# A change to a kernel

A Trainium2 kernel in raw Bass. Each change is traced through the code before it is run; then its result is given, and at the end why.

## The inputs

From the reference program:

~~~python
kernel_name = 'mk_gnn_resnorm_d4_gnn_r32_d0b686'
~~~

The reference program's inputs, by name, type and shape:

~~~text
x: float32 [3125, 256]
src: int32 [50000]
dst: int32 [50000]
edge_attr_3: float32 [50000, 3]
edge_weight: float32 [50000]
L0_gnn_weight: float32 [512, 256]
L0_gnn_bias: float32 [256]
L1_gnn_W: float32 [256, 256]
L1_gnn_a_src: float32 [8, 32]
L1_gnn_a_dst: float32 [8, 32]
L1_gnn_edge_W: float32 [256, 3]
L1_gnn_edge_b: float32 [256]
L1_gnn_bias: float32 [256]
L2_gnn_W_gcn: float32 [256, 64]
L2_gnn_b_gcn: float32 [64]
L2_gnn_g0: float32 [64]
L2_gnn_beta0: float32 [64]
L2_gnn_W1: float32 [64, 256]
L2_gnn_a_src1: float32 [4, 64]
L2_gnn_a_dst1: float32 [4, 64]
L2_gnn_b1: float32 [256]
L2_gnn_g1: float32 [256]
L2_gnn_beta1: float32 [256]
L2_gnn_W2: float32 [256, 256]
L2_gnn_a_src2: float32 [4, 64]
L2_gnn_a_dst2: float32 [4, 64]
L2_gnn_b2: float32 [256]
L2_gnn_g2: float32 [256]
L2_gnn_beta2: float32 [256]
L3_gnn_l0_w1: float32 [256, 256]
L3_gnn_l0_b1: float32 [256]
L3_gnn_l0_g1: float32 [256]
L3_gnn_l0_be1: float32 [256]
L3_gnn_l0_w2: float32 [256, 256]
L3_gnn_l0_b2: float32 [256]
L3_gnn_l0_g2: float32 [256]
L3_gnn_l0_be2: float32 [256]
L3_gnn_l1_w1: float32 [256, 256]
L3_gnn_l1_b1: float32 [256]
L3_gnn_l1_g1: float32 [256]
L3_gnn_l1_be1: float32 [256]
L3_gnn_l1_w2: float32 [256, 256]
L3_gnn_l1_b2: float32 [256]
L3_gnn_l1_g2: float32 [256]
L3_gnn_l1_be2: float32 [256]
L3_gnn_l2_w1: float32 [256, 256]
L3_gnn_l2_b1: float32 [256]
L3_gnn_l2_g1: float32 [256]
L3_gnn_l2_be1: float32 [256]
L3_gnn_l2_w2: float32 [256, 256]
L3_gnn_l2_b2: float32 [256]
~~~

## The kernel

This version passes the check below. Parts that the changes do not touch are left out, as marked.

~~~python
from contextlib import ExitStack
import concourse.bass as bass
from concourse import mybir
P = 128
N = 3125
NT = 25
NP = NT * P
E = 50000
ET = 392
EB, EQ = 4, 98
S = ET + NT - 1
SB, SQ = 4, 104
UN, HU = 16, 8
RS = 96
RING = [0, 1, 2, 3, 4, 7]
CW = 512
NC = 7
# ... lines 18 to 21 left out
CT = 4
HOLD, GRP = 8, 5
NG = NT // GRP
# ... lines 25 to 29 left out
D = 256
GW = 272
DC = D // P
BIG = 1.0e30
# ... lines 34 to 43 left out
NODE_CHUNKS = [(c * 512, min(512, NP - c * 512)) for c in range((NP + 511) // 512)]
# ... lines 45 to 57 left out
def build(nc, a):
    with ExitStack() as ctx:
# ... lines 60 to 67 left out
        cols = shared_sb[:, UN * GW:UN * GW + 2 * NP].rearrange("p (c n) -> p c n", c=2)
# ... lines 69 to 71 left out
        accum = sb("accum", [P, NT, GW])
# ... lines 73 to 82 left out
        alpha = score_sb[:, NT * GW:NT * GW + S * 8].rearrange("p (s h) -> p s h", s=S)
        peak = score_sb[:, NT * GW + S * 8:NT * GW + 2 * S * 8].rearrange("p (s h) -> p s h", s=S)
# ... lines 85 to 96 left out
        reset_f = sb("reset_f", [SQ, SB, P])
        reset_r = sb("reset_r", [SQ, SB, P])
        with_first = sb("with_first", [SQ, SB, P])
        with_last = sb("with_last", [SQ, SB, P])
        carry_ok = sb("carry_ok", [8, S + 1])
        through_f = sb("through_f", [8, S])
        through_r = sb("through_r", [8, S])
# ... lines 104 to 106 left out
        ident = sb("ident", [P, P])
        before = sb("before", [P, P])
# ... lines 109 to 111 left out
        small = sb("small", [P, NT, 8])
        deg = sb("deg", [P, NT, 2])
        weights = sb("weights", [P, 4, GW])
# ... lines 115 to 120 left out
        bnsc = sb("bnsc", [P, 2, 4])
        attr_w = sb("attr_w", [AK, D])
        attr_wb = sb("attr_wb", [AK, D], BF16)
        carry_c = sb("carry_c", [SQ, SB, 8])
# ... lines 125 to 130 left out
        flat_p = score_sb[:, NT * GW + S * 8:NT * GW + 2 * S * 8]
        mixed = flat_p[:, 0:2 * QU * 8 * MIX].rearrange("p (r u w) -> p r u w", r=2, u=QU * 8)
        apart = flat_p[:, 2176:2176 + 2 * QU * P].rearrange("p (h e) -> p h e", h=2)
# ... lines 134 to 140 stand in the diff
        src_b = flat_a[:, 0:152].bitcast(BF16)[:, 0:3 * 4 * NT].rearrange("p (m h t) -> p m h t", m=3, h=4)
        dst_b = flat_a[:, 152:152 + NT * 12].bitcast(BF16).rearrange("p (t m h) -> p t m h", t=NT, m=3)
        src_b8 = flat_a[:, 6400:6400 + 3 * 8 * NT // 2].bitcast(BF16).rearrange("p (m n) -> p m n", m=3)
# ... lines 144 to 155 left out
        ew_g = flat_a[0:SQ, 1024:1536].rearrange("p (b e) -> p b e", b=SB)
        srow_i = flat_c[0:SQ, 2048:2560].rearrange("p (b e) -> p b e", b=SB).bitcast(I32)
        attr_g = flat_c[0:SQ, 2560:4608].rearrange("p (b e) -> p b e", b=SB)
        attr_b = flat_a[0:SQ, 3072:3072 + SB * 6 * P].bitcast(BF16).rearrange("p (b m e) -> p b m e", b=SB, m=3)
# ... lines 160 to 167 stand in the diff
        same_f, same_r = [v[:, :, :].rearrange("p b e -> p (b e)") for v in (reset_f, reset_r)]
        neigh_t = flat_a[:, 0:NT * D].rearrange("p (t c n) -> p t c n", t=NT, c=DC)
        l0 = resid[:, :, :].rearrange("p t d -> p (t d)")
        wide0 = flat_a[:, 2048:2560].bitcast(BF16).rearrange("p (h e) -> p h e", h=2)
# ... lines 172 to 217 left out
        ps = ctx.enter_context(nc.psum_tensor("ps", [P, 8, 512], F32))
# ... lines 219 to 240 left out
        step_mm = sem("step_mm")
# ... lines 242 to 248 left out
        adj_in = [sem(f"adj_in{r}") for r in range(HOLD)]
# ... lines 250 to 252 left out
        def by_layer(name, *counts):
            return [(f"{name}{k}", c) for k, c in enumerate(counts)]
# ... lines 255 to 258 left out
        gin = [(n, 2 * len(NODE_CHUNKS)) for n in ("gin_mm1_0", "gin_mm2_0", "gin_mm1_1", "gin_mm2_1", "gin_mm1_2")]
        norms = [(n, 1) for n in ("gcn", "gat1", "gat2", "gin0a", "gin0b", "gin1a", "gin1b", "gin2a")]
        rooted = [("ln0", NG), ("deg", 1), ("ln1", NG)] + [(n, 1) for n in ("bn_gcn", "bn_gat1", "bn_gat2")] + [("ln2", NC)] + [(n, 1) for n in ("bn_gin0a", "bn_gin0b",
                                   "bn_gin1a", "bn_gin1b", "bn_gin2a")] + [("ln3", NG)]
# ... lines 263 to 271 stand in the diff
                  [(f"{n}{k}", c) for k in (1, 2) for n, c in (("gat_in", NC), ("self_sub", 1), ("gat_out", NG))] + [("elu2", NC)],
                  [("weighted1", 2), ("self_w1", 1), ("weighted2", 2), ("self_w2", 1)], [("apart", S // QU), ("gaps", 3 * (S // HU))], [("x1_back", 16), ("x2_back", 16)], [("step_mask", EB), ("te", 1), ("adj_rows", 1), ("adj_ev", 1), ("keys", 1), ("attr_split", 1), ("pre", 1)], [("te_ps", 1), ("adj_tp", 1), ("steps_ps", 1), ("early_one", 1)],
# ... lines 274 to 279 left out
        for group in shared:
            base, signal = 0, sem("s_" + group[0][0])
# ... lines 282 to 284 left out
        def done(name):
            if name not in stage:
                stage[name] = (sem("s_" + name), 0)
            return stage[name][0]
        def count(name, n):
            return done(name), stage[name][1] + n
# ... lines 291 to 321 left out
        def _(sp):
# ... lines 323 to 365 left out
            for g in range(NG):
# ... lines 367 to 371 left out
                for k in range(NACC):
                    into = flat_a[:, g * GRP * D:(g + 1) * GRP * D] if k == 0 else group_in[g][k - 1]
# ... lines 374 to 441 left out
            def ring_in(into, lap, first, last):
                for j in range(first, last):
                    at = lap * NC * GRP + j
                    n, g = (j % 2, j // 2) if into == "gin" and j < 2 * GRP else (j // GRP, j % GRP)
                    if at >= HOLD:
                        sp.wait_ge(adj_used, at - HOLD + 1)
                    put(ring[into][:, at % HOLD, :, :].rearrange("p c w -> p (c w)"), adj_view[SEQ[n], g], adj_in[at % HOLD])
            def own_rows(k):
                sp.wait_ge(step_mm, RS + k * S + (LAPS - 1) * RS + 3 * HU)
# ... lines 451 to 453 left out
            put(weights[:, 2:4, 0:64], a["L2_gnn_W_gcn"].rearrange("(c p) n -> p c n", p=P), done("ld_gcn"))
            for u in range(NACC):
                sp.wait_ge(moved[u], counts_at[u])
            sp.wait_ge(step_mm, RS + (LAPS - 1) * RS + 3 * HU)
# ... lines 458 to 468 stand in the diff
            own_rows(1)
            score_rows(2)
            own_rows(2)
            sp.wait_ge(step_mm, RS + 2 * S + (LAPS - 1) * RS + 6 * HU)
            put(resid[:, :, :], t_resid.rearrange("(t p) d -> p t d", p=P), done("x2_back"))
            for l in range(3):
                if l == 0:
                    sp.wait_ge(*count("gat_out2", NG))
# ... lines 477 to 479 left out
                else:
                    sp.wait_ge(*count(f"gin_mm2_{l - 1}", 2 * len(NODE_CHUNKS)))
# ... lines 482 to 492 left out
        def _(pool):
# ... lines 494 to 541 left out
            def gathers(g, tab, w, ready, n):
# ... lines 543 to 552 left out
                def into(i, h, first=False):
# ... lines 554 to 583 left out
        def _(pe):
# ... lines 585 to 591 left out
            def tiles_of(first, n):
                pe.load(tn_regs[0:n], tn_i[0:1, bass.ds(first, n)])
                return [pe.snap(r, min_val=0, max_val=NT - 1) for r in tn_regs[0:n]]
# ... lines 595 to 667 left out
            def first_layer_nodes():
# ... lines 669 to 674 left out
                for g in range(NG + 2):
# ... lines 676 to 683 left out
                    if g >= 2:
# ... lines 685 to 689 left out
                        for t in now:
                            pe.wait_ge(*count("node_turn_ev", turn_at["l1", t] + 1))
# ... lines 692 to 704 stand in the diff
                pe.load(tn_regs, tn_i[0:1, bass.ds(first, UN)])
                return [pe.snap(r, min_val=0, max_val=NT - 1) for r in tn_regs]
            def look_up(k, H):
# ... lines 708 to 753 left out
                else:
                    with pe.Fori(0, S // UN // 2) as i:
# ... lines 756 to 786 stand in the diff
                    for b in range(SB):
                        mm = pe.transpose(ps[0:SQ, h, b * P:(b + 1) * P], alpha[:, b * SQ:(b + 1) * SQ, h], ident[:, :])
                    mm.then_inc(done(f"al_t{k}"), 1)
                pe.wait_ge(*count(f"scan_f{k}", 4))
                for b in range(SB):
                    mm = pe.transpose(ps[0:4, 4, b * SQ:(b + 1) * SQ], run_f[:, :, b * P + P - 1], ident[0:SQ, 0:SQ])
                mm.then_inc(done(f"ends{k}"), 1)
                pe.wait_ge(*count(f"scan_r{k}", 4))
                for b in range(SB):
                    mm = pe.transpose(ps[0:4, 7, b * SQ:(b + 1) * SQ], run_max[:, :, b * P], ident[0:SQ, 0:SQ])
                mm.then_inc(done(f"ends{k}"), 1)
                for way, into in enumerate((into_f, into_r)):
                    pe.wait_ge(*count(f"carried{k}", way + 1))
                    for b in range(SB):
                        mm = pe.transpose(ps[0:SQ, 5 + way, b * 8:b * 8 + 4], into[0:4, b * SQ:(b + 1) * SQ], ident[0:4, 0:4])
                    mm.then_inc(done(f"carry_t{k}"), 1)
                for b in range(SB):
                    pe.wait_ge(*count(f"segs_done{k}", b + 1))
# ... lines 805 to 850 left out
            def gin_sum(l, turned):
# ... lines 852 to 893 left out
                for i in range(3, NC):
                    main(i)
                    fold(i - 1)
# ... lines 897 to 909 stand in the diff
            for k in (1, 2):
                pe.wait_ge(*count(f"ld_gat{k}", 16))
                pe.wait_ge(*count(f"folded{k}", 1))
                node_rows(f"gat{k}", (0,) if k == 1 else (2, 3), 64 if k == 1 else P, GW, lambda t: count(f"gat_in{k}", t // CT + 1))
# ... lines 914 to 919 left out
            pe.wait_ge(*count("norm2", NC))
            for l in range(3):
                def turned(t):
                    for u in range(0, CT) if t == 0 else range(t + CT - 1, min(t + CT, NT)):
                        pe.wait_ge(*count(f"gin_h{l - 1}", u // CT + 1))
                        if u >= CT:
                            pe.wait_ge(*count(f"rest_gin{l}", u - CT + 1))
                        for c in range(DC):
                            mm = pe.transpose(ps[:, 4 + u % 4, c * P:c * P + P], accum_t[:, c, u * P:(u + 1) * P], ident[:, :])
                        mm.then_inc(done(f"gint{l - 1}_tp"), 1)
# ... lines 930 to 950 left out
        def _(act):
# ... lines 952 to 996 left out
            def turned(name, p, c, dst, bank=0, tiles=range(NT)):
                for t in tiles:
                    act.wait_ge(*count(name + "_tp", t + 1))
                    act.activation(dst[0:p, 0:c, t * P:(t + 1) * P], ps[0:p, bank + t % 4, 0:c * P].rearrange("p (c n) -> p c n", c=c),
                                   ACT.Copy).then_inc(done(name + "_ev"), 1)
            def root(name):
                act.wait_ge(*count("var_" + name, 1))
                src, dst = roots[name]
                act.activation(dst, src, ACT.Sqrt).then_inc(done("std_" + name), 1)
            def rows_out(name, w, scale=None, tiles=range(NT)):
                for t in tiles:
                    act.wait_ge(*count(name + "_mm", t + 1))
                    act.activation(hrows[:, t, 0:w], ps[:, 4 + t % 4, 0:w], ACT.Copy,
                                   scale=1.0 if scale is None else scale(t)).then_inc(done(name + "_ev"), 1)
# ... lines 1011 to 1030 left out
            def first_indices(g):
                if g > 0:
                    act.wait_ge(step_mm, RS + S * g)
                for h in range(RS // HU):
                    index(g, 0, h)
            def one_hot(g, i, h):
# ... lines 1037 to 1042 left out
                act.activation(onehot[:, pair, :], onehot[:, pair, :], ACT.Relu, bias=ones[:, 0:1], scale=-1.0).then_inc(oh_ready, 1)
            def edge_weights(g, i, h):
                now = bass.ds(RS * i + HU * h, HU)
                now_w = ps[:, 5 + h % 2, 0:HU * 8].rearrange("p (u c) -> p u c", u=HU)
                act.activation(now_w, alpha[:, now, :], ACT.Copy)
                act.activation(around[g][place(g, i, h)][:, :, D:D + 8], alpha[:, now, :], ACT.Copy).then_inc(w_ready, 1)
            def first_one_hots(g):
# ... lines 1050 to 1060 stand in the diff
                act.memzero(flat_a[:, 6080:NT * GW])
                act.wait_ge(*count(f"scan_r{k}", 4))
                act.wait_ge(*count(f"ends{k}", 1))
                act.memzero(flat_a[:, 0:2048])
                act.wait_ge(*count(f"carry_t{k}", 2))
                act.memzero(flat_a[:, 4352:6080])
                act.wait_ge(*count(f"alpha_sub{k}", 1))
                act.activation(alpha[:, 0:SQ, 0:4], alpha[:, 0:SQ, 0:4], ACT.Exp).then_inc(done(f"exp{k}"), 1)
# ... lines 1069 to 1072 left out
                act.wait_ge(*count(f"alpha_sub{k}", 2))
                act.activation(alpha[:, SQ:S, 0:4], alpha[:, SQ:S, 0:4], ACT.Exp).then_inc(done(f"exp{k}"), 1)
                act.wait_ge(*count(f"weighted{k}", 2))
            def prepare(g):
                lap = RS // HU
                def after(i, h, to_index=None):
# ... lines 1079 to 1081 left out
                    edge_weights(g, *at)
                    act.wait_ge(step_mm, RS + S * g + RS * i + HU * h + HU)
# ... lines 1084 to 1093 stand in the diff
                for h in range(lap):
                    tail = h - place(g, LAPS, 0)
# ... lines 1096 to 1098 left out
            def keep_rows(ready, n):
                act.wait_ge(*count(ready, n))
                act.dma_start(t_resid.rearrange("(t p) d -> p t d", p=P), resid[:, :, :]).then_inc(done("kept"), 16)
            def split(name, n, src, p0, rest, p1, ready, ahead=None):
                for t in range(n + 1):
                    if ahead is not None:
                        ahead(t)
                    if t < n:
                        act.wait_ge(*ready(t))
                        act.activation(p0(t), src(t), ACT.Copy).then_inc(done("p0_" + name), 1)
# ... lines 1109 to 1120 stand in the diff
                act.activation(dst, ps[:, n % 4, 0:D].rearrange("p (c n) -> p c n", c=DC), ACT.Copy).then_inc(done("node_turn_ev"), 1)
            def first_layer_nodes():
                for g in range(NG + 2):
# ... lines 1124 to 1126 left out
                    if 1 <= g <= NG:
                        now = slice(GRP * (g - 1), GRP * g)
                        act.wait_ge(*count("var_ln0", g))
                        act.activation(small[:, now, 1], small[:, now, 0], ACT.Sqrt).then_inc(done("std_ln0"), 1)
                    if g >= 2:
# ... lines 1132 to 1138 left out
                        for t in now:
                            n = product_at["l1", t]
                            act.wait_ge(*count("node_mm", n + 1))
                            act.activation(hrows[:, t, 0:GW], ps[:, 4 + n % 4, 0:GW], ACT.Copy).then_inc(done("l1_ev"), 1)
            def normalise(k, n, now):
                act.wait_ge(*count(f"ln{k}", n))
                for t in now:
                    last = act.activation(resid[:, t, :], resid[:, t, :], ACT.Identity, bias=small[:, t, 3:4], scale=small[:, t, 2:3])
                last.then_inc(done(f"norm{k}"), 1)
# ... lines 1148 to 1151 left out
            put_table(0)
            first_indices(0)
# ... lines 1154 to 1178 stand in the diff
                  lambda g: count("carry_ev_gcn", 1))
# ... lines 1180 to 1188 stand in the diff
                    last = act.activation(cols[:, c, n0:n0 + w], cols[:, c, n0:n0 + w], ACT.Identity, bias=bnsc[:, c, 3:4], scale=bnsc[:, c, 0:1])
                last.then_inc(done(f"elu_x{k}"), 1)
            def raised(k, j):
                n0, w = NODE_CHUNKS[j]
# ... lines 1193 to 1200 stand in the diff
                act.wait_ge(*count("kept", 32))
                gat_weights(k)
                prepare(k)
                act.wait_ge(*count(f"self_sub{k}", 1))
                act.activation(small[:, :, 0:4], small[:, :, 0:4], ACT.Exp).then_inc(done(f"self_w{k}"), 1)
# ... lines 1206 to 1226 left out
            def biased(name, dst, bias):
                n = 0
                for n0, w in NODE_CHUNKS:
                    for m in range(DC):
                        act.wait_ge(*count(name, n + 1))
                        act.activation(dst[:, m, n0:n0 + w], ps[:, 4 + n % 4, 0:w], ACT.Identity,
                                       bias=vec(bias, m)).then_inc(done(name + "_ev"), 1)
                        n += 1
            def relu_scaled(name, buf, ready, j):
                n0, w = NODE_CHUNKS[j]
# ... lines 1237 to 1270 left out
        def _(dve):
            chain = [0]
            def link(ins):
                chain[0] += 1
                ins.then_inc(dv, 1)
                dve.wait_ge(dv, chain[0])
# ... lines 1277 to 1432 left out
            def spread(k, now):
                for t in now:
                    last = dve.bn_stats(stats[:, t, 0:6], resid[:, t, :])
                link(last)
                for t in now:
                    last = dve.bn_aggr(mv[:, t, :], stats[:, t, 0:6])
                link(last)
                at = slice(now[0], now[-1] + 1)
                dve.tensor_scalar(small[:, at, 0], mv[:, at, 1], LN_EPS, None, ALU.add).then_inc(done(f"var_ln{k}"), 1)
# ... lines 1442 to 1446 left out
            group = lambda g: range(GRP * g, GRP * g + GRP)
# ... lines 1448 to 1462 left out
            def node_scores(k, H, name):
# ... lines 1464 to 1472 left out
                else:
                    src = node_s[:, :, 0:4].rearrange("p t h -> p h t")
# ... lines 1475 to 1484 left out
            def edge_scores(k, H):
# ... lines 1486 to 1501 left out
                def of_edges(i, q):
# ... lines 1503 to 1518 left out
                    dve.tensor_reduce(alpha[:, now, :], by_head, AX.X, ALU.add).then_inc(done("sc_dv"), 1)
# ... lines 1520 to 1531 left out
                            of_nodes(2 * i + q // 4, q % 4)
# ... lines 1533 to 1577 stand in the diff
                for h in range(4):
                    dve.wait_ge(*count(f"al_t{k}", h + 1))
                    dve.tensor_tensor_scan(run_f[:, h, :], same_f, ps[0:SQ, h, 0:SB * P], -BIG, ALU.add, ALU.max).then_inc(done(f"scan_f{k}"), 1)
# ... lines 1581 to 1594 stand in the diff
                dve.wait_ge(*count(f"scan_r{k}", 4))
                dve.wait_ge(*count(f"carry_t{k}", 1))
                link(dve.tensor_copy(carry_c[:, :, 0:4], ps[0:SQ, 5, 0:8 * SB].rearrange("p (b h) -> p b h", b=SB)[:, :, 0:4]))
# ... lines 1598 to 1601 left out
                dve.wait_ge(*count(f"carry_t{k}", 2))
                link(dve.tensor_copy(carry_c[:, :, 4:8], ps[0:SQ, 6, 0:8 * SB].rearrange("p (b h) -> p b h", b=SB)[:, :, 0:4]))
                for b in range(SB):
                    for h in range(4):
                        last = joined(1, with_last, b, h)
                    last.then_inc(done(f"segs_done{k}"), 1)
                near, far = slice(0, SQ), slice(SQ, S)
                run_of = ps[:, 0:4, 0:S].rearrange("p h s -> p s h")
                dve.wait_ge(*count(f"peak_t{k}", SB))
                link(dve.tensor_tensor(peak[:, near, 0:4], run_of[:, near, :], peak[:, near, 4:8], ALU.max))
                dve.tensor_tensor(alpha[:, near, 0:4], alpha[:, near, 0:4], peak[:, near, 0:4], ALU.subtract).then_inc(done(f"alpha_sub{k}"), 1)
# ... lines 1613 to 1617 left out
            def far_weights(k):
                far = slice(SQ, S)
                dve.wait_ge(*count(f"exp{k}", 2))
                dve.tensor_tensor(alpha[:, far, 4:8], alpha[:, far, 0:4], peak[:, far, 0:4], ALU.mult).then_inc(done(f"weighted{k}"), 1)
            def add_up(g, w, H):
                def prepare(i, h):
# ... lines 1624 to 1630 left out
                    dve.tensor_tensor(v, v, now_w[:, :, 0:H].unsqueeze(3).to_broadcast([P, HU, H, D // H]), ALU.mult).then_inc(msg_ready, 1)
                def add(i, h):
                    step = RS * i + HU * h
                    dve.load(tn_regs, tn_i[0:1, bass.ds(step, HU)])
                    for u in range(HU):
                        at = dve.snap(tn_regs[u], min_val=0, max_val=NT - 1)
                        dve.wait_ge(step_mm, S * g + step + u + RS + 1)
                        dve.wait_ge(step_acc, S * g + step + u + len(RING))
                        bank = ps[:, RING[(HU * h + u) % len(RING)], 0:w]
                        to = accum[:, bass.ds(at, 1), 0:w]
                        dve.tensor_tensor(to, to, bank.unsqueeze(1), ALU.add).then_inc(step_acc, 1)
                lap = RS // HU
# ... lines 1643 to 1648 stand in the diff
                        add(i, h)
                for h in range(lap):
# ... lines 1651 to 1657 left out
            def split(name, n, src, p0, rest, p1, p2):
                for t in range(n + 1):
                    if t < n:
                        dve.wait_ge(*count("p0_" + name, t + 1))
                        dve.tensor_tensor(rest(t), src(t), p0(t), ALU.subtract).then_inc(done("rest_" + name), 1)
                    if t > 0:
                        dve.wait_ge(*count("p1_" + name, t))
                        dve.tensor_tensor(p2(t - 1), rest(t - 1), p1(t - 1), ALU.subtract).then_inc(done("split_" + name), 1)
# ... lines 1666 to 1719 left out
            for g in range(NG):
                now = span(group(g))
                dve.wait_ge(*count("node_turn", turn_at["l1", group(g)[-1]] + 1))
                dve.tensor_tensor(resid[:, now, :], resid[:, now, :], row("L1_gnn_bias").unsqueeze(1).to_broadcast([P, GRP, D]), ALU.add
# ... lines 1724 to 1730 stand in the diff
            dve.wait_ge(*count("kept", 16))
            dve.wait_ge(*count("early_one", 1))
# ... lines 1733 to 1740 left out
            dve.reciprocal(deg[:, :, 1], deg[:, :, 1]).then_inc(done("dinv"), 1)
            dve.wait_ge(*count("x1_back", 16))
            for g in range(NG + 1):
                if g < NG:
                    now = span(group(g))
# ... lines 1746 to 1754 stand in the diff
            dve.wait_ge(adj_used, GRP)
            dve.tensor_reduce(c_gcn, ps[:, 0:2, 0:192].rearrange("p v (m d) -> p v d m", m=3), AX.X, ALU.add).then_inc(done("carry_ev_gcn"), 1)
# ... lines 1757 to 1775 left out
            for k in (1, 2):
# ... lines 1777 to 1804 left out
                def below(j):
                    n0, w = NODE_CHUNKS[j]
                    dve.wait_ge(*count(f"elu_x{k}", j + 1))
                    dve.tensor_scalar(accum_t[:, :, n0:n0 + w], cols[:, :, n0:n0 + w], -1.0, None, ALU.min).then_inc(done(f"elu_neg{k}"), 1)
                def joined(j):
                    n0, w = NODE_CHUNKS[j]
                    dve.wait_ge(*count(f"elu_exp{k}", j + 1))
                    dve.scalar_tensor_tensor(cols[:, :, n0:n0 + w], cols[:, :, n0:n0 + w], -1.0, accum_t[:, :, n0:n0 + w], ALU.max, ALU.add
                                             ).then_inc(done("gat_in2" if k == 1 else "elu2"), 1)
# ... lines 1814 to 1861 left out
def kernel(**inputs):
# ... lines 1863 to 1867 left out
    def tiles(x, fill, n):
# ... lines 1869 to 1871 left out
    src, dst = v["src"].astype(np.int32), v["dst"].astype(np.int32)
# ... lines 1873 to 1903 left out
~~~

## The check

Each version is built for the chip and then run in the instruction-level simulator with its race detector on. The run must end, and the outputs must be finite and agree with the reference within bounds. A version can fail by a data race, a semaphore race, a deadlock, NaN or inf, wrong values, a read of memory that it has not written, or a refusal by the build. The simulator fills memory that was never written with NaN and refuses most reads of bytes that still belong to an earlier tile.

## Change 1, to the kernel above

~~~diff
--- before.py
+++ after.py
@@ -134,7 +134,6 @@
         hot_t = flat_o[:, 0:2 * QU * P].rearrange("p (h e) -> p h e", h=2)
         hot_k = flat_s[:, 1024:1024 + 2 * QU * P].bitcast(BF16).rearrange("p (h n e) -> p h n e", h=2, n=2)
         enc = accum[:, 0:16, 0:D]
-        segs = accum[0:SQ, :, :].rearrange("p t w -> p (t w)")[:, 0:8 * SB * P].rearrange("p (h b e) -> p h b e", h=8, b=SB)
         flat_a = accum[:, :, :].rearrange("p t w -> p (t w)")
         flat_h = score_sb[:, 0:NT * GW]
         wide = flat_a[:, 16 * GW:16 * GW + UN * P].bitcast(BF16).rearrange("p (q n e) -> p q n e", q=UN // QU, n=2)
@@ -160,8 +159,8 @@
         mask_t = flat_c[0:EQ, 4608:4608 + EB * S].rearrange("p (b s) -> p b s", b=EB)
         tmp = flat_a[:, 0:2048]
         first_keys, last_keys = flat_o[0:8, 1024:1024 + S], flat_o[0:8, 1440:1440 + S]
-        carry, carry2 = flat_a[0:8, 4352:4352 + S + 2], flat_a[0:8, 4800:4800 + S]
         edge_keys = flat_c[0:SQ, 6272:6272 + 2 * SB * 8].rearrange("p (n b e) -> p n b e", n=2, b=SB)
+        run_8 = flat_a[0:SQ, 0:8 * SB * P].rearrange("p (h e) -> p h e", h=8)
         run_f, run_max = [flat_a[0:SQ, j * 2048:(j + 1) * 2048].rearrange("p (h e) -> p h e", h=4) for j in range(2)]
         carried_f, carried_r = flat_a[0:8, 4352:4352 + S + 2], flat_a[0:8, 5216:5216 + S + 2]
         into_f, into_r = flat_a[0:8, 4800:4800 + S], flat_a[0:8, 5664:5664 + S]
@@ -263,9 +262,9 @@
         shared = [runs("_tp", *turns), runs("_ev", *turns), runs("_mm", *products), runs("_ev", *products),
                   gin, runs("_ev", *gin), [("var_" + n, c) for n, c in rooted], [("std_" + n, c) for n, c in rooted],
                   [("bnsc_" + n, c) for n, c in norms],
-                  by_layer("al_t", 8, 4, 4), by_layer("scan_f", 8, 4, 4), by_layer("scan_r", 8, 4, 4), by_layer("peak_t", 8, 4, 4),
-                  by_layer("peak_ev", 8, 1, 1), by_layer("ends", 2, 2, 2), by_layer("carried", 2, 2, 2), by_layer("carry_t", 2, 2, 2),
-                  by_layer("segs_done", 1, 4, 4), by_layer("lrelu", 1, 1, 1), by_layer("alpha_sub", 1, 2, 2), by_layer("exp", 1, 2, 2),
+                  by_layer("al_t", 8, 4, 4), by_layer("scan_f", 8, 4, 4), by_layer("scan_r", 8, 4, 4), by_layer("peak_t", 4, 4, 4),
+                  [(f"peak_ev{k}", 1) for k in (1, 2)], by_layer("ends", 2, 2, 2), by_layer("carried", 2, 2, 2), by_layer("carry_t", 2, 2, 2),
+                  by_layer("segs_done", 4, 4, 4), by_layer("lrelu", 1, 1, 1), by_layer("alpha_sub", 2, 2, 2), by_layer("exp", 3, 2, 2),
                   by_layer("scores", 1, 1, 1), by_layer("ln", NG, NG, NC, NG), by_layer("gin_z", NC, NC, NC), by_layer("gin_h", NC, NC), by_layer("norm", NG, NG, NC, NG),
                   [(f"elu_neg{k}", NC) for k in (1, 2)], [(f"elu_exp{k}", NC) for k in (1, 2)], [(f"elu_x{k}", NC) for k in (1, 2)],
                   [(f"elu_bias{k}", 1) for k in (1, 2)],
@@ -458,11 +457,11 @@
             put(resid[:, :, :], t_resid.rearrange("(t p) d -> p t d", p=P), done("x1_back"))
             for u in range(NACC):
                 sp.wait_ge(gath[u], counts_at[NACC + u] + 16 * GU * (S // (NACC * GU)))
-            sp.wait_ge(*count("norm1", 1))
-            ring_in("gcn", 0, 0, 3)
+            sp.wait_ge(step_mm, RS + S)
+            ring_in("gcn", 0, 0, HOLD)
             sp.wait_ge(*count("gcn_ev", NT))
             put(weights[0:64, 0, 0:D], a["L2_gnn_W1"], done("ld_gat1"))
-            ring_in("gcn", 0, 3, NC * GRP)
+            ring_in("gcn", 0, HOLD, NC * GRP)
             score_rows(1)
             sp.wait_ge(*count("gcn_mm", NT))
             put(weights[:, 2:4, 0:D], a["L2_gnn_W2"].rearrange("(c p) n -> p c n", p=P), done("ld_gat2"))
@@ -692,13 +691,13 @@
                             product("l1", t, [(cols[:, c, t * P:(t + 1) * P], weights[:, c, 0:GW]) for c in range(DC)])
                 pe.wait_ge(*count("l1_ev", NT))
             first_layer_nodes()
-            def node_rows(name, chunks, p, w, ready, tiles=range(NT)):
+            def node_rows(name, chunks, p, w, ready, tiles=range(NT), src=lambda j, t: cols[:, j, t * P:(t + 1) * P]):
                 for t in tiles:
                     pe.wait_ge(*ready(t))
                     if t >= 4:
                         pe.wait_ge(*count(name + "_ev", t - 3))
                     for j, c in enumerate(chunks):
-                        mm = pe.matmul(ps[:, 4 + t % 4, 0:w], cols[0:p, j, t * P:(t + 1) * P], weights[0:p, c, 0:w],
+                        mm = pe.matmul(ps[:, 4 + t % 4, 0:w], src(j, t)[0:p], weights[0:p, c, 0:w],
                                        start=(j == 0), stop=(j == len(chunks) - 1))
                     mm.then_inc(done(name + "_mm"), 1)
             def tiles_at(first):
@@ -756,31 +755,33 @@
                         for half in range(2):
                             sixteen_steps(2 * i + half, half)
                 pe.wait_ge(*count("dst_used", 4 * (S // UN) * (k + 1) + 2))
-            def max_segments(k, H):
-                pe.wait_ge(*count(f"lrelu{k}", 1))
-                for h in range(H):
+            def max_of_layer1_runs():
+                pe.wait_ge(*count("lrelu0", 1))
+                for h in range(8):
                     if h >= 4:
-                        pe.wait_ge(*count(f"scan_f{k}", h - 3))
+                        pe.wait_ge(*count("scan_f0", h - 3))
                     for b in range(SB):
                         mm = pe.transpose(ps[0:SQ, h % 4, b * P:(b + 1) * P], alpha[:, b * SQ:(b + 1) * SQ, h], ident[:, :])
-                    mm.then_inc(done(f"al_t{k}"), 1)
-                for way, at in (("f", P - 1), ("r", 0)):
-                    pe.wait_ge(*count(f"scan_{way}{k}", H))
+                    mm.then_inc(done("al_t0"), 1)
+                pe.wait_ge(*count("scan_f0", 8))
+                for b in range(SB):
+                    mm = pe.transpose(ps[0:8, 4, b * SQ:(b + 1) * SQ], run_8[:, :, b * P + P - 1], ident[0:SQ, 0:SQ])
+                mm.then_inc(done("ends0"), 1)
+                pe.wait_ge(*count("scan_r0", 8))
+                for b in range(SB):
+                    mm = pe.transpose(ps[0:8, 7, b * SQ:(b + 1) * SQ], run_8[:, :, b * P], ident[0:SQ, 0:SQ])
+                mm.then_inc(done("ends0"), 1)
+                for way, into in enumerate((into_f, into_r)):
+                    pe.wait_ge(*count("carried0", way + 1))
                     for b in range(SB):
-                        mm = pe.transpose(ps[0:H, 4, b * SQ:(b + 1) * SQ], segs[:, 0:H, b, at], ident[0:SQ, 0:SQ])
-                    mm.then_inc(done(f"ends{k}"), 1)
-                    pe.wait_ge(*count(f"carried{k}", 1 if way == "f" else 2))
-                    for b in range(SB):
-                        mm = pe.transpose(ps[0:SQ, 5, b * 8:b * 8 + H], carry2[0:H, b * SQ:(b + 1) * SQ], ident[0:H, 0:H])
-                    mm.then_inc(done(f"carry_t{k}"), 1)
-                pe.wait_ge(*count(f"segs_done{k}", 1))
-                for h in range(H):
-                    if h >= 4:
-                        pe.wait_ge(*count(f"peak_ev{k}", h - 3))
-                    for b in range(SB):
-                        mm = pe.transpose(ps[:, h % 4, b * SQ:(b + 1) * SQ], segs[:, h, b, :], ident[0:SQ, 0:SQ])
-                    mm.then_inc(done(f"peak_t{k}"), 1)
-                pe.wait_ge(*count(f"peak_ev{k}", H))
+                        mm = pe.transpose(ps[0:SQ, 5 + way, b * 8:b * 8 + 8], into[:, b * SQ:(b + 1) * SQ], ident[0:8, 0:8])
+                    mm.then_inc(done("carry_t0"), 1)
+                for b in range(SB):
+                    pe.wait_ge(*count("segs_done0", b + 1))
+                    for h in range(8):
+                        mm = pe.transpose(ps[:, h, b * SQ:(b + 1) * SQ], run_8[:, h, b * P:(b + 1) * P], ident[0:SQ, 0:SQ])
+                    mm.then_inc(done("peak_t0"), 1)
+                pe.wait_ge(*count("alpha_sub0", 2))
             def max_of_runs(k):
                 pe.wait_ge(*count(f"lrelu{k}", 1))
                 for h in range(4):
@@ -897,13 +898,13 @@
                 fold(NC - 1)
             pe.wait_ge(*count("ld_attrw", 16))
             look_up(0, 8)
-            max_segments(0, 8)
+            max_of_layer1_runs()
             add_up(0, D + 9)
             pe.wait_ge(*count("ld_gcn", 16))
             for g in range(NG):
                 now = range(GRP * g, GRP * g + GRP)
                 turn("x2", D, lambda t, c: resid[:, t, c * P:c * P + P], 0, lambda t: count("norm1", t // GRP + 1), now)
-                node_rows("gcn", (2, 3), P, 64, lambda t: count("x2_ev", t + 1), now)
+                node_rows("gcn", (2, 3), P, 64, lambda t: count("x2_ev", t + 1), now, lambda j, t: neigh_t[:, t, j, :])
             pe.wait_ge(*count("gcn_ev", NT))
             gcn_sum()
             turn("gcnt", 64, lambda t, c: accum[:, t, 0:64], 4, lambda t: count("gcn_out", max(NC - 1, SEQ.index(t // CT) + 1)))
@@ -1050,11 +1051,23 @@
                 act.wait_ge(*count("dst_mm", 4 * (S // UN) * (g + 1) + 2))
                 for h in range(2):
                     one_hot(g, 0, h)
-            def clear_sums(k, H):
-                act.wait_ge(*count(f"lrelu{k}", 1))
+            def layer1_weights():
+                act.wait_ge(*count("lrelu0", 1))
                 act.wait_ge(*count("adj_zero", 16 * NT))
-                act.memzero(flat_a[:, H * SB * P:4352])
-                act.memzero(flat_a[:, 5216:NT * GW])
+                act.memzero(flat_a[:, 4096:4352])
+                act.memzero(flat_a[:, 6080:NT * GW])
+                act.wait_ge(*count("carry_t0", 2))
+                act.memzero(flat_a[:, 4352:6080])
+                act.wait_ge(*count("kept", 16))
+                act.wait_ge(*count("alpha_sub0", 1))
+                act.activation(alpha[:, 0:SQ, :], alpha[:, 0:SQ, :], ACT.Exp).then_inc(done("exp0"), 1)
+                act.wait_ge(*count("exp0", 1))
+                for h in range(2):
+                    edge_weights(0, 0, h)
+                act.memzero(flat_a[:, 2048:4096]).then_inc(done("exp0"), 1)
+                act.wait_ge(*count("alpha_sub0", 2))
+                act.activation(alpha[:, SQ:S, :], alpha[:, SQ:S, :], ACT.Exp).then_inc(done("exp0"), 1)
+                act.wait_ge(*count("exp0", 3))
             def gat_weights(k):
                 act.wait_ge(*count(f"lrelu{k}", 1))
                 act.memzero(flat_a[:, 4096:4352])
@@ -1084,10 +1097,6 @@
                     one_hot(g, *at)
                     if to_index is not None:
                         index(g, *to_index)
-                if g == 0:
-                    act.wait_ge(*count("kept", 16))
-                    for h in range(2):
-                        edge_weights(0, 0, h)
                 with act.Fori(0, LAPS - 1) as i:
                     for h in range(lap):
                         after(i, h, (i + 1, h))
@@ -1109,12 +1118,6 @@
                     if t > 0:
                         act.wait_ge(*count("rest_" + name, t))
                         act.activation(p1(t - 1), rest(t - 1), ACT.Copy).then_inc(done("p1_" + name), 1)
-            def weights_of(k, H):
-                for h in range(H):
-                    act.wait_ge(*count(f"peak_t{k}", h + 1))
-                    act.activation(peak[:, :, h], ps[:, h % 4, 0:S], ACT.Copy).then_inc(done(f"peak_ev{k}"), 1)
-                act.wait_ge(*count(f"alpha_sub{k}", 1))
-                act.activation(alpha[:, :, 0:H], alpha[:, :, 0:H], ACT.Exp).then_inc(done(f"exp{k}"), 1)
             def turned_tile(kind, t, dst):
                 n = turn_at[kind, t]
                 act.wait_ge(*count("node_turn", n + 1))
@@ -1154,25 +1157,27 @@
             keep_rows("l1_biased", NG)
             encoded()
             first_one_hots(0)
-            clear_sums(0, 8)
-            weights_of(0, 8)
-            act.wait_ge(*count("exp0", 1))
+            layer1_weights()
             prepare(0)
             root("deg")
-            for g in range(NG + 1):
-                if g < NG:
-                    now = slice(GRP * g, GRP * g + GRP)
-                    act.wait_ge(*count("var_ln1", g + 1))
-                    act.activation(small[:, now, 1], small[:, now, 0], ACT.Sqrt).then_inc(done("std_ln1"), 1)
-                if g == 0:
-                    act.wait_ge(*count("dinv", 1))
-                if g > 0:
-                    now = range(GRP * g - GRP, GRP * g)
-                    normalise(1, g, now)
-                    turned("x2", P, 2, cols, tiles=now)
-                    rows_out("gcn", 64, lambda t: deg[:, t, 1:2], now)
+            five = lambda g: slice(GRP * g, GRP * g + GRP)
+            tiles_of = lambda g: range(GRP * g, GRP * g + GRP)
+            def rooted_five(g):
+                act.wait_ge(*count("var_ln1", g + 1))
+                act.activation(small[:, five(g), 1], small[:, five(g), 0], ACT.Sqrt).then_inc(done("std_ln1"), 1)
+            rooted_five(0)
+            act.wait_ge(*count("dinv", 1))
+            normalise(1, 1, tiles_of(0))
+            for g in range(NG):
+                if g + 1 < NG:
+                    rooted_five(g + 1)
+                for t in tiles_of(g):
+                    act.wait_ge(*count("x2_tp", t + 1))
+                    act.activation(neigh_t[:, t, :, :], ps[:, t % 4, 0:D].rearrange("p (c n) -> p c n", c=DC), ACT.Copy).then_inc(done("x2_ev"), 1)
+                if g + 1 < NG:
+                    normalise(1, g + 2, tiles_of(g + 1))
+                rows_out("gcn", 64, lambda t: deg[:, t, 1:2], tiles_of(g))
             keep_rows("norm1", NG)
-            five = lambda g: slice(GRP * g, GRP * g + GRP)
             split("gcn", 5, lambda g: hrows[:, five(g), 0:64], lambda g: h_gcn[:, five(g), 0, :], lambda g: rest_gcn[:, five(g), :],
                   lambda g: h_gcn[:, five(g), 1, :], lambda g: count("gcn_ev", GRP * (g + 1)))
             split("cgcn", 1, lambda g: c_gcn[0:EQ, 1, :], lambda g: cb_gcn[:, 0, :], lambda g: crest_gcn, lambda g: cb_gcn[:, 1, :],
@@ -1180,9 +1185,13 @@
             turned("gcnt", 64, 1, cols, 4)
             root("bn_gcn")
             act.wait_ge(*count("bnsc_gcn", 1))
-            for n0, w in NODE_CHUNKS:
-                act.activation(cols[0:64, 0, n0:n0 + w], cols[0:64, 0, n0:n0 + w], ACT.Identity, bias=bnsc[0:64, 0, 1:2],
-                               scale=bnsc[0:64, 0, 0:1]).then_inc(done("gat_in1"), 1)
+            for j in range(NC + 1):
+                if j < NC:
+                    n0, w = NODE_CHUNKS[j]
+                    act.activation(cols[0:64, 0, n0:n0 + w], cols[0:64, 0, n0:n0 + w], ACT.Identity, bias=bnsc[0:64, 0, 1:2],
+                                   scale=bnsc[0:64, 0, 0:1]).then_inc(done("gat_in1"), 1)
+                if j > 0:
+                    rows_out("gat1", GW, tiles=range(CT * j - CT, min(CT * j, NT)))
             def shifted(k, j):
                 n0, w = NODE_CHUNKS[j]
                 for c in range(DC):
@@ -1193,8 +1202,6 @@
                 act.wait_ge(*count(f"elu_neg{k}", j + 1))
                 act.activation(accum_t[:, :, n0:n0 + w], accum_t[:, :, n0:n0 + w], ACT.Exp, bias=ones[:, 0:1]).then_inc(done(f"elu_exp{k}"), 1)
             for k in (1, 2):
-                if k == 1:
-                    rows_out("gat1", GW)
                 put_table(k)
                 first_indices(k)
                 first_one_hots(k)
@@ -1533,45 +1540,46 @@
                 dve.wait_ge(*count("src_used", 4 * (S // UN) * (k + 1) + 2))
                 dve.wait_ge(*count("dst_used", 4 * (S // UN) * (k + 1) + 2))
                 dve.wait_ge(*count("sc_dv", 2 + S // QU * (k + 1)))
-            def softmax(k, H):
-                al = alpha[:, :, 0:H]
-                dve.scalar_tensor_tensor(al, al, 0.2, al, ALU.mult, ALU.max).then_inc(done(f"lrelu{k}"), 1)
-                dve.wait_ge(*count(f"lrelu{k}", 1))
-                for h in range(H):
-                    dve.wait_ge(*count(f"al_t{k}", h + 1))
-                    for b in range(SB):
-                        last = dve.tensor_tensor_scan(segs[:, h, b, :], reset_f[:, b, :], ps[0:SQ, h % 4, b * P:(b + 1) * P], -BIG, ALU.add, ALU.max)
-                    last.then_inc(done(f"scan_f{k}"), 1)
-                dve.wait_ge(*count(f"scan_f{k}", H))
-                for way in (0, 1):
-                    dve.wait_ge(*count(f"ends{k}", way + 1))
-                    if way == 0:
-                        link(dve.memset(carry[:, 0:1], -BIG))
-                        link(dve.tensor_tensor_scan(carry[0:H, 1:S + 1], through_f[0:H, :], ps[0:H, 4, 0:S], -BIG, ALU.add, ALU.max))
-                        dve.tensor_tensor(carry2[0:H, :], carry[0:H, 0:S], carry_ok[0:H, 0:S], ALU.add).then_inc(done(f"carried{k}"), 1)
-                    else:
-                        link(dve.memset(carry[:, S:S + 1], -BIG))
-                        link(dve.tensor_tensor_scan(carry[0:H, S - 1::-1], through_r[0:H, ::-1], ps[0:H, 4, S - 1::-1], -BIG, ALU.add, ALU.max))
-                        dve.tensor_tensor(carry2[0:H, :], carry[0:H, 1:S + 1], carry_ok[0:H, 1:S + 1], ALU.add).then_inc(done(f"carried{k}"), 1)
-                    dve.wait_ge(*count(f"carry_t{k}", way + 1))
-                    link(dve.tensor_copy(carry_c[:, :, 0:H], ps[0:SQ, 5, 0:8 * SB].rearrange("p (b h) -> p b h", b=SB)[:, :, 0:H]))
-                    same = with_first if way == 0 else with_last
-                    for h in range(H):
-                        for b in range(SB):
-                            last = dve.scalar_tensor_tensor(segs[:, h, b, :], same[:, b, :], carry_c[:, b, h:h + 1], segs[:, h, b, :], ALU.add, ALU.max)
-                    if way == 1:
-                        last.then_inc(done(f"segs_done{k}"), 1)
-                        break
-                    link(last)
-                    for h in range(H):
-                        for b in range(SB):
-                            last = dve.tensor_tensor_scan(segs[:, h, b, ::-1], reset_r[:, b, ::-1], segs[:, h, b, ::-1], -BIG, ALU.add, ALU.max)
-                    last.then_inc(done(f"scan_r{k}"), H)
-                    dve.wait_ge(*count(f"scan_r{k}", H))
-                dve.wait_ge(*count(f"peak_ev{k}", H))
-                dve.tensor_tensor(al, al, peak[:, :, 0:H], ALU.subtract).then_inc(done(f"alpha_sub{k}"), 1)
-                link(dve.memset(flat_a[:, 0:H * SB * P], 0.0))
-                link(dve.memset(flat_a[:, 4352:5216], 0.0))
+            def carries_of(k, H):
+                dve.memset(carried_f[:, 0:1], -BIG)
+                link(dve.memset(carried_r[:, S:S + 1], -BIG))
+                dve.wait_ge(*count(f"ends{k}", 1))
+                link(dve.tensor_tensor_scan(carried_f[0:H, 1:S + 1], through_f[0:H, :], ps[0:H, 4, 0:S], -BIG, ALU.add, ALU.max))
+                dve.tensor_tensor(into_f[0:H, :], carried_f[0:H, 0:S], carry_ok[0:H, 0:S], ALU.add).then_inc(done(f"carried{k}"), 1)
+                dve.wait_ge(*count(f"ends{k}", 2))
+                link(dve.tensor_tensor_scan(carried_r[0:H, S - 1::-1], through_r[0:H, ::-1], ps[0:H, 7, S - 1::-1], -BIG, ALU.add, ALU.max))
+                dve.tensor_tensor(into_r[0:H, :], carried_r[0:H, 1:S + 1], carry_ok[0:H, 1:S + 1], ALU.add).then_inc(done(f"carried{k}"), 1)
+            def layer1_softmax():
+                dve.scalar_tensor_tensor(alpha[:, :, :], alpha[:, :, :], 0.2, alpha[:, :, :], ALU.mult, ALU.max).then_inc(done("lrelu0"), 1)
+                for h in range(8):
+                    dve.wait_ge(*count("al_t0", h + 1))
+                    dve.tensor_tensor_scan(run_8[:, h, :], same_f, ps[0:SQ, h % 4, 0:SB * P], -BIG, ALU.add, ALU.max).then_inc(done("scan_f0"), 1)
+                dve.wait_ge(*count("scan_f0", 8))
+                dve.wait_ge(*count("ends0", 1))
+                for h in range(8):
+                    dve.tensor_tensor_scan(run_8[:, h, ::-1], same_r[:, ::-1], run_8[:, h, ::-1], -BIG, ALU.add, ALU.max).then_inc(done("scan_r0"), 1)
+                carries_of(0, 8)
+                def joined(same, b, h, carry):
+                    return dve.scalar_tensor_tensor(run_8[:, h, b * P:(b + 1) * P], same[:, b, :], carry, run_8[:, h, b * P:(b + 1) * P], ALU.add, ALU.max)
+                def carries_in(way):
+                    dve.wait_ge(*count("carry_t0", way + 1))
+                    link(dve.tensor_copy(carry_c[:, :, :], ps[0:SQ, 5 + way, 0:8 * SB].rearrange("p (b h) -> p b h", b=SB)))
+                dve.wait_ge(*count("scan_r0", 8))
+                carries_in(0)
+                for b in range(SB):
+                    for h in range(8):
+                        last = joined(with_first, b, h, carry_c[:, b, h:h + 1])
+                link(last)
+                carries_in(1)
+                for b in range(SB):
+                    for h in range(8):
+                        last = joined(with_last, b, h, carry_c[:, b, h:h + 1])
+                    last.then_inc(done("segs_done0"), 1)
+                near, far = slice(0, SQ), slice(SQ, S)
+                run_of = ps[:, 0:8, 0:S].rearrange("p h s -> p s h")
+                dve.wait_ge(*count("peak_t0", SB))
+                dve.tensor_tensor(alpha[:, near, :], alpha[:, near, :], run_of[:, near, :], ALU.subtract).then_inc(done("alpha_sub0"), 1)
+                dve.tensor_tensor(alpha[:, far, :], alpha[:, far, :], run_of[:, far, :], ALU.subtract).then_inc(done("alpha_sub0"), 1)
             def gat_softmax(k):
                 al = alpha[:, :, 0:4]
                 dve.scalar_tensor_tensor(al, al, 0.2, al, ALU.mult, ALU.max).then_inc(done(f"lrelu{k}"), 1)
@@ -1581,14 +1589,7 @@
                 for h in range(4):
                     dve.wait_ge(*count(f"scan_f{k}", h + 1))
                     dve.tensor_tensor_scan(run_max[:, h, ::-1], same_r[:, ::-1], run_f[:, h, ::-1], -BIG, ALU.add, ALU.max).then_inc(done(f"scan_r{k}"), 1)
-                dve.memset(carried_f[:, 0:1], -BIG)
-                link(dve.memset(carried_r[:, S:S + 1], -BIG))
-                dve.wait_ge(*count(f"ends{k}", 1))
-                link(dve.tensor_tensor_scan(carried_f[0:4, 1:S + 1], through_f[0:4, :], ps[0:4, 4, 0:S], -BIG, ALU.add, ALU.max))
-                dve.tensor_tensor(into_f[0:4, :], carried_f[0:4, 0:S], carry_ok[0:4, 0:S], ALU.add).then_inc(done(f"carried{k}"), 1)
-                dve.wait_ge(*count(f"ends{k}", 2))
-                link(dve.tensor_tensor_scan(carried_r[0:4, S - 1::-1], through_r[0:4, ::-1], ps[0:4, 7, S - 1::-1], -BIG, ALU.add, ALU.max))
-                dve.tensor_tensor(into_r[0:4, :], carried_r[0:4, 1:S + 1], carry_ok[0:4, 1:S + 1], ALU.add).then_inc(done(f"carried{k}"), 1)
+                carries_of(k, 4)
                 def joined(way, same, b, h):
                     return dve.scalar_tensor_tensor(run_max[:, h, b * P:(b + 1) * P], same[:, b, :], carry_c[:, b, 4 * way + h:4 * way + h + 1],
                                                     run_max[:, h, b * P:(b + 1) * P], ALU.add, ALU.max)
@@ -1643,6 +1644,9 @@
                 prepare(0, 0)
                 if g > 0:
                     far_weights(g)
+                else:
+                    link(dve.memset(flat_a[:, 0:2048], 0.0))
+                    dve.wait_ge(*count("exp0", 2))
                 with dve.Fori(0, LAPS - 1) as i:
                     for h in range(lap):
                         prepare(i + (h + 1) // lap, (h + 1) % lap)
@@ -1724,7 +1728,7 @@
                                   ).then_inc(done("l1_biased"), 1)
             node_scores(0, 8, "l1_ev")
             edge_scores(0, 8)
-            softmax(0, 8)
+            layer1_softmax()
             for h in range(2):
                 dve.wait_ge(hot_kept[h], 16 * (S // QU // 2) + 16)
             link(dve.memset(shared_sb[:, :].rearrange("p (u w) -> p u w", w=GW)[:, :, D + 8:D + 9], 1.0))
@@ -1746,9 +1750,10 @@
                     of_head = accum[:, now, 0:D].rearrange("p t (h d) -> p t h d", h=8)
                     link(dve.tensor_tensor(of_head, of_head, heads(peak_n[:, now, :], 8, 32), ALU.mult))
                     link(dve.tensor_tensor(resid[:, now, :], resid[:, now, :], accum[:, now, 0:D], ALU.add))
-                    spread(1, group(g))
                 if g > 0:
                     centred(1, g, group(g - 1))
+                if g < NG:
+                    spread(1, group(g))
             five = lambda g: slice(GRP * g, GRP * g + GRP)
             split("gcn", 5, lambda g: hrows[:, five(g), 0:64], lambda g: h_gcn[:, five(g), 0, :], lambda g: rest_gcn[:, five(g), :],
                   lambda g: h_gcn[:, five(g), 1, :], lambda g: h_gcn[:, five(g), 2, :])
~~~

### Trace

**Step 1. The diff, hunk by hunk.**
- Views: `segs`, `carry` and `carry2` go. `run_8` is `flat_a[0:SQ, 0:4096]` as 8 heads of 512.
- Semaphore table: `peak_t` 4, `segs_done` 4, `alpha_sub` 2 and `exp` 3 for layer 0. `peak_ev0` goes.
- SP: the gcn ring waits `step_mm >= RS + S` and fills 8 slots early instead of 3.
- PE `node_rows`: gains `src`.
- PE: `max_segments` becomes `max_of_layer1_runs`, using banks 0-3, 4, 7, 5, 6, then 0-7.
- PE main: gcn products read `neigh_t`.
- ACT: `clear_sums` and `weights_of` become `layer1_weights`. `prepare` loses its g == 0 edge weights.
- ACT: the x2/gcn loop is reordered into `neigh_t`, and the gat1 row copies are interleaved with `gat_in1`.
- DVE: `softmax` becomes `carries_of` and `layer1_softmax`. `add_up` gains a memset and a wait on `exp0`. `spread` moves after `centred`.

**Step 2. Names and views.** `run_8` has 8*4*128 = 4096 columns on 104 partitions, and `run_8[:, :, b * P + P - 1]` is [104, 8], transposed into [8, 104]. Four of those fill 416 = S columns. `carried_f` ends at 4352+418 = 4770, `into_f` at 5216, `carried_r` at 5634, `into_r` at 6080, so none overlap each other or `run_8`. Other uses of `segs` could stand only in left-out lines; none is printed.

**Step 3. Counts for layer 0.** `al_t0` 8, `scan_f0` 8, `scan_r0` 8 (one each), `ends0` 2, `carried0` 2, `carry_t0` 2, `segs_done0` 4 (one per b), `peak_t0` 4, `alpha_sub0` 2. `exp0` gets 1 from the near Exp, 2 from the memzero of 2048:4096 and 3 from the far Exp. All match the table.

**Step 4. Scans.** Head 0 transposes into bank 0 and DVE scans it. Head 4 reuses bank 0 after `scan_f0` 1, and head 7 reuses bank 3 after 4. The reverse scans run in place after `dve.wait_ge(*count("ends0", 1))`, so PE has finished reading the forward ends. PE reads the reverse ends after `scan_r0` 8 and writes bank 7, while DVE may read bank 4. Different banks, so this closes.

**Step 5. Carries and joins.** `carries_of(0, 8)` waits for each `ends0`. PE writes banks 5 and 6 after `carried0` 1 and 2. DVE copies bank 5, joins all 32 pieces, links the last, copies bank 6 with a link, then joins again. Could PE's peak transpose for b = 0 overwrite a bank DVE still reads? `segs_done0` 1 comes after the linked copy of bank 6, the last PSUM read before the joins. The b = 1 joins touch only SBUF columns 128-255 of each head, while PE reads columns 0-127. Closed.

**Step 6. ACT clears of the sums.** 4096:4352 and 6080:6800 miss the carries. 4352:6080 comes after `carry_t0` 2, when both `into` views have been read. 2048:4096 comes after `alpha_sub0` 1, which follows `peak_t0` 4, so PE is done with `run_8`. DVE clears 0:2048 and waits `exp0` 2 before the first add. The whole accumulator is zero by then.

**Step 7. The end of the layer-1 softmax, PSUM side.** Now all eight banks hold run maxima: `run_of = ps[:, 0:8, 0:S].rearrange("p h s -> p s h")`. DVE issues two subtractions. The near one reads columns 0-103 of banks 0-7 and raises `alpha_sub0` to 1. The far one reads `run_of[:, far, :]`, columns 104-415 of banks 0-7, and raises it to 2.

ACT meanwhile runs `act.wait_ge(*count("alpha_sub0", 1))`, the near Exp, `act.wait_ge(*count("exp0", 1))`, then `edge_weights(0, 0, h)` for h = 0, 1. That function begins `now_w = ps[:, 5 + h % 2, 0:HU * 8]...` and `act.activation(now_w, alpha[:, now, :], ACT.Copy)`: ACT writes bank 5, then bank 6, columns 0-63, on 128 partitions. The wait `act.wait_ge(*count("alpha_sub0", 2))` stands after both calls and after a memzero.

Does anything else order the far subtraction before that write? `kept` is a DMA count. `exp0` 1 is ACT's own increment. PE's wait for `alpha_sub0` 2 does not feed ACT here. Nothing does.

**Step 8. Do the two overlap in time?** The far subtraction covers 312*8 = 2496 elements per partition. With a PSUM operand the Trainium skill's VectorE page gives 1x, so at least 2496/0.96 = 2600 ns. The near Exp covers 104*8 = 832 elements: about 186 + 0.833*832 = 880 ns. Leaving out any table load for the Exp, ACT reaches bank 5 about 0.9 us into a 2.6 us read whose innermost dimension walks the heads, so banks 5 and 6 are visited every eight elements. They can overlap.

The columns differ (0-63 against 104-415), so no byte is shared. The Trainium skill's PSUM page states that two engines in one bank and quadrant at once collide even at disjoint columns, ScalarE write against VectorE read included. The GAT path reads only `ps[:, 0:4, ...]` there, so banks 5 and 6 are free in that path; widening to eight heads removes that separation.

**Step 9. SBUF side of the same window.** Near Exp writes alpha steps 0-103; far subtraction writes 104-415; edge weights read 0-15. The far subtraction's range is disjoint from the other two. PE's ring banks 0-4 and 7 are written only after `pe.wait_ge(*count("alpha_sub0", 2))`.

**Step 10. `neigh_t` over accum.** Tile t goes to 256t..256t+255. Group g ends at 1280(g+1), below accum group g's end 1360(g+1). ACT writes it after `x2_tp`, hence after `norm1` g+1 and `ln1` g+1, which follow the linked add reading accum group g. No unread group is overwritten.

**Step 11. Progress of the norm loop.** DVE: spread 0; centred 1 then spread 1; and so on. ACT roots five g+1 before copying x2 of group g, then normalises g+1. Centred g needs root g-1, already issued. PE's gcn tile 4 needs `gcn_ev` 1, which ACT gives after that normalise, and the normalise does not need PE. No cycle. For gat1, rows of chunk j-1 follow `gat_in1` j, with tiles 24..24 last.

**Step 12. Early ring.** `step_mm >= RS + S` marks the end of layer 1's matmuls. The bytes of `ring["gcn"]` are in left-out lines, so this stays undecided; the x2 turn no longer writes `cols`.

**Step 13. Weighing.** Counts, clears, carries and the norm loop hold. The certain fault is in Steps 7 and 8: ACT writes banks 5 and 6 with no order against DVE's far read of the same banks. It comes before any output, and its bytes are disjoint, so values alone would not show it first. The forecast is a PSUM bank conflict reported by the race detector.

Verdict before the run: it fails with a data race (chance of passing: 12 in 100).

### Result

The version failed with a data race.

~~~text
PsumBankConflict: PSUM bank conflict (core 0): Activation WRITE(ps) and the earlier DVE READ(ps) both use PSUM bank 5, partitions 0-31, and nothing orders them: the earlier instruction is DVE instruction #1956 and engine Activation is only synchronized with DVE instructions through #1955.
Prior Instruction I-22148 : DVE TensorTensor out=[dt.float32@score_sb_set+7632:[[13456, 128], [1, 2496]]] in=[dt.float32@score_sb_set+7632:[[13456, 128], [1, 2496]], dt.float32@ps_set+104:[[4096, 128], [1, 312], [512, 8]]] op=AluOpType.subtract  update:S[s_alpha_sub0]++1
Current Instruction I-16048 : ACT Activation wait:S[s_exp0]>=1 out=[dt.float32@ps_set+2560:[[4096, 128], [1, 64]]] in=[dt.float32@score_sb_set+6800:[[13456, 128], [1, 64]], 0, 1, 0] func=ActivationFunctionType.Copy 
~~~

## Trying a fix

Steps 7 and 8 found this fault: I-16048 is the first bank 5 write of `edge_weights(0, 0, h)`, behind only `exp0` 1; I-22148 is the far subtraction, DVE #1956, with 2496 elements over eight banks. Activation is ordered only through #1955, the near one. The wait for `alpha_sub0` 2 must precede both calls, which also covers bank 6.

~~~diff
--- before.py
+++ after.py
@@ -1063,8 +1063,8 @@
                 act.activation(alpha[:, 0:SQ, :], alpha[:, 0:SQ, :], ACT.Exp).then_inc(done("exp0"), 1)
                 act.wait_ge(*count("exp0", 1))
+                act.wait_ge(*count("alpha_sub0", 2))
                 for h in range(2):
                     edge_weights(0, 0, h)
                 act.memzero(flat_a[:, 2048:4096]).then_inc(done("exp0"), 1)
-                act.wait_ge(*count("alpha_sub0", 2))
                 act.activation(alpha[:, SQ:S, :], alpha[:, SQ:S, :], ACT.Exp).then_inc(done("exp0"), 1)
                 act.wait_ge(*count("exp0", 3))
~~~

Both ScalarE writes, to banks 5 and 6, now follow the second `alpha_sub0` increment, so the far read is finished. DVE reaches that increment without needing `w_ready` or `exp0`, so no cycle arises, and every count stays as it was. The near Exp keeps its place before the far subtraction ends. The remaining risk is a fault hidden behind this one, most likely in the early `gcn` ring, whose bytes stand in left-out lines, or in `neigh_t`. Chance of passing: 82 in 100.

The patched version passed the check.

The pass confirms that a wait for `alpha_sub0` 2 before both calls orders the bank 5 and 6 writes in the simulator; the patched version was not run on a chip. It cures the fault, giving up overlap of the edge weights and of the `flat_a[:, 2048:4096]` memzero with the far read; the memzero could stand before the wait. "behind only `exp0` 1" is too narrow: `alpha_sub0` 1 and `kept` 16 also precede. The ring forecast guessed at left-out lines.

## Why change 1 failed

The deciding rule comes from the PSUM page: it goes by bank and quadrant, not bytes. Before the change, ACT copied the maxima to SBUF `peak`, DVE subtracted once from there, and ACT waited for that one count. The page reports an error for a ScalarE write against a VectorE read; the reader mostly gets wrong data, while a write colliding only with a read landed intact. On a chip this was not run.

The trace in hindsight. Step 7 decided it, and Step 8 supplied the bank rule. The message confirms bank 5; bank 6 follows from the same lines and is likely. Step 12 left the bytes of `ring["gcn"]` undecided, since they stand in left-out lines; the patched version keeps that early fill, so the check has no objection to it. Steps 10 and 11, on `neigh_t` and the norm loop, are likewise borne out by that pass, in the simulator only.

To carry over. When a PSUM read is split into two instructions with a count each, or widened to more banks, check that every access of another engine to one of those banks, in a 32-partition quadrant that the read covers, is ordered before or after each part of it that uses that bank, even where the columns differ.
